# A change to a kernel

A Trainium2 kernel in raw Bass. Each change is traced through the code before it is run; then its result is given, and at the end why.

## The inputs

From the reference program:

~~~python
kernel_name = 'mk_adj_preln_d2_adj_512_28f7ba'
~~~

The reference program's inputs, by name, type and shape:

~~~text
x: float32 [128, 128, 512]
adj: float32 [128, 128]
L0_gnn_b: float32 [128]
L1_gnn_Wq: float32 [512, 512]
L1_gnn_bq: float32 [512]
L1_gnn_Wk: float32 [512, 512]
L1_gnn_bk: float32 [512]
L1_gnn_Wv: float32 [512, 512]
L1_gnn_bv: float32 [512]
~~~

## The kernel

This version passes the check below. Parts that the changes do not touch are left out, as marked.

~~~python
from contextlib import ExitStack
import numpy as np
import concourse.bass as bass
from concourse import mybir
ALU = mybir.AluOpType
ACT = mybir.ActivationFunctionType
F32 = mybir.dt.float32
F16 = mybir.dt.float16
U32 = mybir.dt.uint32
AX = mybir.AxisListType
P = 128
H, HD = 8, 64
GROUP = 4
RING = 8
X_RING, Y_RING = 10, 4
H_SCALE = 2.0 ** 11
W_SCALE = 2.0 ** 14
P_SCALE = 2.0 ** -21
BIAS_SHARE = 2.0 ** -8
EXP_BITS = 0x7F800000
UP_BITS = float((2 * 127 + 14) << 23)
PEAK_FLOOR = 2.0 ** -32
LOAD_AHEAD, MOMENTS_AHEAD, NORM_AHEAD, TURN_AHEAD, PREP_AHEAD = 7, 6, 5, 5, 2
ATTN_BEHIND, OUT_BEHIND, STORE_BEHIND = 5, 6, 7
V_BEHIND, V_OUT_BEHIND, Y_BEHIND, BV_BEHIND = 5, 6, 6, 4
HT_GROUPS = 3
FIRST_PART = 2
WARM_PRODUCTS = (32, 40, 20)
def graph_layers(nc, x, adj, b0, wq, bq, wk, bk, wv, bv, out):
    B, N, D = x.shape
    assert N == P and D == H * HD and B % (2 * GROUP) == 0 and ATTN_BEHIND % 2 == 1
    KC = D // P
    VW = HD + 1
    VP = HD + 2
    with ExitStack() as ctx:
        def sb(name, shape, dt=F32):
            return ctx.enter_context(nc.sbuf_tensor(name, shape, dt))
        def ps(name, shape, dt=F32):
            return ctx.enter_context(nc.psum_tensor(name, shape, dt))
        def sem(name):
            return ctx.enter_context(nc.semaphore(name))
# ... lines 42 to 46 left out
        w_raw = sb("w_raw", [P, 3, KC, D])
        w16 = sb("w16", [P, 3, 2, KC, D], F16)
        bias_rows = sb("bias_rows", [2 * KC + 1, P])
        bias_cols = sb("bias_cols", [P, 2 * KC + 1])
        bv_rows = sb("bv_rows", [P, D])
        peak = sb("peak", [P, 4])
        peak_all = sb("peak_all", [P, 4])
        pow2 = sb("pow2", [P, 4])
        up = sb("up", [P, 4])
        down = sb("down", [P, 4])
        undo = sb("undo", [P, 3])
        redo = sb("redo", [P, 3])
        score_scale = sb("score_scale", [P, 1])
        peak_floor = sb("peak_floor", [P, 4])
        bqk_peak = sb("bqk_peak", [P, 2])
        w_peak = sb("w_peak", [P, 4])
        q_peaks = sb("q_peaks", [P, KC])
        bqk_up = sb("bqk_up", [P, 2, KC])
        minus_half = sb("minus_half", [P, 1])
        eps = sb("eps", [P, 1])
        plus_minus = sb("plus_minus", [P, 2])
        x_in = sb("x_in", [P, X_RING, D])
        x1 = sb("x1", [P, RING, D])
        y = sb("y", [P, Y_RING, D])
        stats = sb("stats", [P, 2, 6])
        mean_var = sb("mean_var", [P, 2, 2])
        var_eps = sb("var_eps", [P, 2, 1])
        inv_std = sb("inv_std", [P, 2, 1])
        h_mul = sb("h_mul", [P, 2, 2])
# ... lines 76 to 88 left out
        probsT = sb("probsT", [P, 2, 2, H, P], F16)
        scaled_sum = sb("scaled_sum", [P, 2, H // 2])
        out_scale = sb("out_scale", [P, GROUP, 2, H // 2])
        proj = ps("proj", [P, 4, 512])
        O_HIGH, AV_BANK = 2, 3
        sc = ps("sc", [P, 4, 512])
        QK_BANKS = (1, 0)
        o_low = proj[:, 1:O_HIGH + 1, 0:H // 2 * VW].rearrange("p t (h e) -> p t h e", e=VW)
        o_late = sc[:, 0:2, 0:H // 2 * VW].rearrange("p t (h e) -> p t h e", e=VW)
        o_last = sc[:, 2:4, 0:H // 2 * VW].rearrange("p t (h e) -> p t h e", e=VW)
        FIRST_BANKS = (proj[:, AV_BANK, :], sc[:, 0, :], sc[:, 1, :], sc[:, 2, :], sc[:, 3, :], proj[:, AV_BANK, :], proj[:, O_HIGH, :])
        FIRST_FREE = (0, 0, 0, 0, 0, 1, 0)
        TURN_BANKS = (proj[:, 0, :], proj[:, 1, :], sc[:, 3, :], sc[:, 1, :])
        BIAS_BANK = sc[:, 2, 0:2 * KC + 1]
        peak_rows = proj[:, O_HIGH, :].rearrange("p (i n) -> p i n", n=P)
        x_loaded = [sem(f"x_loaded{i}") for i in range(X_RING)]
        y_stored = [sem(f"y_stored{i}") for i in range(Y_RING)]
        adj_loaded, bv_loaded, bias_loaded = sem("adj_loaded"), sem("bv_loaded"), sem("bias_loaded")
        bias_turned, bias_cols_done = sem("bias_turned"), sem("bias_cols_done")
        w_loaded = [sem(f"w_loaded{j}") for j in range(3)]
        q_loaded = [sem(f"q_loaded{c}") for c in range(KC)]
        ident_step, pool_const = sem("ident_step"), sem("pool_const")
        peak_done, peak_rows_ready, peak_all_done, scale_step, scale_done = (
            sem("peak_done"), sem("peak_rows_ready"), sem("peak_all_done"), sem("scale_step"), sem("scale_done"))
        floor_done, q_peaks_done = sem("floor_done"), sem("q_peaks_done")
        w_peak_done, down_done, undo_done, redo_done, bias_done, score_scale_done = (
            sem("w_peak_done"), sem("down_done"), sem("undo_done"), sem("redo_done"), sem("bias_done"), sem("score_scale_done"))
        mask_done, adjT_ready, heads_done, rests_done = sem("mask_done"), sem("adjT_ready"), sem("heads_done"), sem("rests_done")
        bn_done, mv_done, norm_step, norm_done = sem("bn_done"), sem("mv_done"), sem("norm_step"), sem("norm_done")
        h32_done, h_head_done, h_rest_done = sem("h32_done"), sem("h_head_done"), sem("h_rest_done")
        turned, ident16_done = sem("turned"), sem("ident16_done")
        hT_first = [sem(f"hT_first{i}") for i in range(GROUP)]
        hT_done = [sem(f"hT_done{i}") for i in range(GROUP)]
        a_ready, a_evac = sem("a_ready"), sem("a_evac")
# ... lines 123 to 132 left out
        def wait(eng, s, count):
            if not isinstance(count, int) or count > 0:
                eng.wait_ge(s, count)
        def in_range(base, k):
            return not isinstance(base, int) or 0 <= base + k < B
        def qk_place(k, u, part):
            return qkT[:, k // GROUP % 2, part, u // KC, u % KC, :, :].rearrange("p g n -> p (g n)")
        MATRICES = (3, 0, 1, 2)
        BY_SCALAR = (B - 6, B - 5, B - 4, B - 3, B - 2)
        bqk = bias_cols[:, 0:2 * KC].rearrange("p (j c) -> p j c", c=KC)
        b0_col = bias_cols[:, 2 * KC:2 * KC + 1]
        HEAD_ORDER = tuple(range(0, H, 2)) + tuple(range(1, H, 2))
        def wait_transposed(eng, k):
            if k < GROUP:
                eng.wait_ge(hT_first[k], 1)
            else:
                eng.wait_ge(hT_done[k % GROUP], 4 * (k - k % GROUP))
        def adjacency_bank(m):
            return FIRST_BANKS[m] if m < len(FIRST_BANKS) else proj[:, AV_BANK, :]
        def v_bank(m):
            return proj[:, QK_BANKS[1] if m >= B - V_BEHIND and m % 2 else AV_BANK, :]
        def last_heads(half):
            return slice(H // 2 * half, H // 2 * half + H // 2)
        def probs_bank(half):
            return proj[:, AV_BANK if half == 0 else QK_BANKS[1], :].bitcast(F16)
        def score_banks(m):
            return sc[:, 2 * (m % 2):2 * (m % 2) + 2, :]
        def masked(m):
            return score_banks(m).rearrange("p t (h n) -> p (t h) n", n=P)
        def last16(part):
            return h16[:, part, :, :].rearrange("p t (h n) -> p (t h) n", n=P)
        def lastT(part):
            return h16[:, GROUP // 2 + part, :, :].rearrange("p t (h n) -> p (t h) n", n=P)
        def half_place(k, u, part, e):
            c = 2 * (u % KC) + e
            return qkT[:, k // GROUP % 2, part, c // KC, c % KC, u // KC * 2:u // KC * 2 + 2, :].rearrange("p g n -> p (g n)")
        def half_pair(k, u, part):
            c = 2 * (u % KC)
            return qkT[:, k // GROUP % 2, part, c // KC, c % KC:c % KC + 2, u // KC * 2:u // KC * 2 + 2, :].rearrange("p c g n -> p c (g n)")
        def o_view(m):
            return o_late if m in (B - 4, B - 2) else o_last if m == B - 1 else o_low
        def group_T(k):
            return hT[:, k // GROUP % HT_GROUPS, :, :, k % GROUP, :].rearrange("p s c n -> p (s c) n")
# ... lines 176 to 178 left out
            def load(base, k):
                if in_range(base, k):
                    wait(sp, xc_done, base + k - X_RING + 1)
                    sp.dma_start(x_in[:, k % X_RING, :], x[base + k, :, :]).then_inc(x_loaded[k % X_RING], 16)
            def store(base, k):
                if in_range(base, k):
                    sp.wait_ge(y_done, base + k + 1)
                    sp.dma_start(out[base + k, :, :], y[:, (base + k) % Y_RING, :]).then_inc(y_stored[(base + k) % Y_RING], 16)
# ... lines 187 to 199 left out
            def transpose(base, k):
                if in_range(base, k):
                    m = base + k
                    sp.wait_ge(h_rest_done, m + 1)
                    wait(sp, qk_ready, 2 * (m - m % GROUP - (HT_GROUPS - 1) * GROUP))
                    wait(sp, v_ready, m + 1 - HT_GROUPS * GROUP)
                    sp.dma_start_transpose(
                        group_T(k),
                        h16[:, k % 4, :, :].rearrange("p s n -> p (s n)")).then_inc(hT_done[k % GROUP], 16)
# ... lines 209 to 214 left out
            def slot(base, k):
                if k + LOAD_AHEAD >= X_RING:
                    load(base, k + LOAD_AHEAD)
                transpose(base, k + TURN_AHEAD)
                store(base, k - STORE_BEHIND)
                transpose_probs(base, k - ATTN_BEHIND if k < B - 2 else k - ATTN_BEHIND + 1)
                if k == B - 3:
                    transpose_probs(base, k - ATTN_BEHIND + 1)
# ... lines 223 to 226 left out
            def store_summed(i):
                m = BY_SCALAR[i]
                sp.wait_ge(y_summed, i + 1)
                sp.dma_start(out[m, :, :], y[:, m % Y_RING, :]).then_inc(y_stored[m % Y_RING], 16)
            def store_last():
                sp.wait_ge(y_done, B - len(BY_SCALAR))
                sp.dma_start(out[B - 1, :, :], y[:, (B - 1) % Y_RING, :]).then_inc(y_stored[(B - 1) % Y_RING], 16)
# ... lines 234 to 241 left out
            store_last()
            store_summed(4)
            for k in range(Y_RING):
                sp.wait_ge(y_stored[k], 16 * (B // Y_RING))
        @block.gpsimd
        def _(pool):
            pool.memset(ident[:, :], 0.0).then_inc(ident_step, 1)
            pool.memset(minus_half[:, :], -0.5).then_inc(pool_const, 1)
            pool.memset(eps[:, :], 1e-5).then_inc(pool_const, 1)
            pool.memset(plus_minus[:, 0:1], H_SCALE).then_inc(pool_const, 1)
            pool.memset(plus_minus[:, 1:2], -H_SCALE).then_inc(pool_const, 1)
            pool.memset(peak_floor[:, 2:4], PEAK_FLOOR).then_inc(floor_done, 1)
            pool.wait_ge(ident_step, 1)
            pool.affine_select(out=ident[:, :], in_=ident[:, :], compare_op=ALU.not_equal, fill=1.0, base=0,
                               pattern=[[-1, P]], channel_multiplier=1).then_inc(ident_step, 1)
            pool.wait_ge(pool_const, 4)
            def norm_scales(base, k):
                if in_range(base, k):
                    r = k % 2
                    m = base + k
                    pool.wait_ge(mv_done, m + 1)
                    pool.tensor_tensor(var_eps[:, r, :], mean_var[:, r, 1:2], eps[:, :], ALU.add).then_inc(norm_step, 1)
                    pool.wait_ge(norm_step, 3 * m + 1)
                    pool.tensor_tensor(inv_std[:, r, :], var_eps[:, r, :], minus_half[:, :],
                                       ALU.pow).then_inc(norm_step, 1)
                    pool.wait_ge(norm_step, 3 * m + 2)
                    wait(pool, h_head_done, m - 1)
                    wait(pool, h32_done, m - 1)
                    pool.tensor_tensor(h_mul[:, r, :], inv_std[:, r, :].to_broadcast([P, 2]), plus_minus[:, :],
                                       ALU.mult).then_inc(norm_step, 1)
                    pool.wait_ge(norm_step, 3 * m + 3)
                    pool.tensor_tensor(h_add[:, r, :], mean_var[:, r, 0:1], h_mul[:, r, 1:2],
                                       ALU.mult).then_inc(norm_done, 1)
            def rest(base, k):
                if in_range(base, k):
                    pool.wait_ge(h32_done, base + k + 1)
                    pool.wait_ge(h_head_done, base + k + 1)
                    if in_range(base, k - 4):
                        pool.wait_ge(a_ready, base + k - 3)
                        wait_transposed(pool, base + k - 4)
                    pool.tensor_tensor(h16[:, k % 4, 1, :], h32[:, k % 2, :], h16[:, k % 4, 0, :],
                                       ALU.subtract).then_inc(h_rest_done, 1)
            def add_bv(base, k):
                if in_range(base, k):
                    m = base + k
                    pool.wait_ge(xc_done, m + 1)
                    pool.tensor_tensor(x1[:, k % RING, :], x1[:, k % RING, :], bv_rows[:, :], ALU.add).then_inc(x1_done, 1)
            def qk_rest(base, k, u):
                if in_range(base, k):
                    count = 2 * (base + k) + u % 2 + 1
                    pool.wait_ge(qk_evac, count)
                    pool.wait_ge(qk_head_done, count)
                    pool.tensor_tensor(qk_place(k, u, 1), qk32[:, u % 2, :], qk_place(k, u, 0),
                                       ALU.subtract).then_inc(qk_rest_done, 1)
# ... lines 296 to 300 left out
                                   ALU.subtract).then_inc(qk_rest_done, 1)
            def probs_rest(base, k):
                if in_range(base, k):
                    pool.wait_ge(probs_head_done, base + k + 1)
                    pool.wait_ge(probs_done, base + k + 1)
                    pool.tensor_tensor(probs16[:, k % 2, 1, :, :], probs[:, :, :], probs16[:, k % 2, 0, :, :],
                                       ALU.subtract).then_inc(probs_rest_done, 1)
            norm_scales(0, 0)
            norm_scales(0, 1)
            rest(0, 0)
            norm_scales(0, 2)
            rest(0, 1)
            norm_scales(0, 3)
            rest(0, 2)
            rest(0, 3)
            norm_scales(0, 4)
            norm_scales(0, 5)
            pool.wait_ge(bv_loaded, 16)
            assert (NORM_AHEAD, MOMENTS_AHEAD) == (5, 6)
            def early_slot(base, k):
                u = 2 * (k % GROUP)
                qk_rest(base, k, u)
                if k == 0:
                    rest(base, 4)
                elif k == 1:
                    norm_scales(base, 7)
                else:
                    rest(base, k + NORM_AHEAD)
                qk_rest(base, k, u + 1)
                if k == 0:
                    rest(base, 5)
                    norm_scales(base, 6)
                elif k == 1:
                    rest(base, 6)
                else:
                    norm_scales(base, k + MOMENTS_AHEAD)
                add_bv(base, k - BV_BEHIND)
            def slot(base, k):
                u = 2 * (k % GROUP)
                rest(base, k + NORM_AHEAD)
                qk_rest(base, k, u)
                norm_scales(base, k + MOMENTS_AHEAD)
                probs_rest(base, k - ATTN_BEHIND)
                qk_rest(base, k, u + 1)
                add_bv(base, k - BV_BEHIND)
# ... lines 346 to 362 left out
            def add_x1(i):
                m = BY_SCALAR[i]
                pool.wait_ge(x1_done, m + 1)
                pool.wait_ge(y_scaled, i + 1)
                pool.tensor_tensor(y[:, m % Y_RING, :], y[:, m % Y_RING, :], x1[:, m % RING, :], ALU.add).then_inc(y_summed, 1)
# ... lines 368 to 385 left out
        def _(act):
            def normalise(base, k):
                if in_range(base, k):
                    m = base + k
                    act.wait_ge(norm_done, m + 1)
                    wait(act, h_rest_done, m - 1)
                    if in_range(base, k - 4):
                        act.wait_ge(a_ready, m - 3)
                        wait_transposed(act, base + k - 4)
                    args = dict(scale=h_mul[:, k % 2, 0:1], bias=h_add[:, k % 2, :])
                    nc.scalar.activation(h32[:, k % 2, :], x_in[:, k % X_RING, :], ACT.Relu, **args).then_inc(h32_done, 1)
                    nc.scalar.activation(h16[:, k % 4, 0, :], x_in[:, k % X_RING, :], ACT.Relu, **args).then_inc(h_head_done, 1)
            def qk_out(base, k, u):
                if in_range(base, k):
                    count = 2 * (base + k) + u % 2 + 1
                    if isinstance(base, int) and base == 0 and k % GROUP % 2 == 0 and k < GROUP:
                        act.wait_ge(bias_done, u // KC + 1)
                    act.wait_ge(qk_ready, count)
                    place = proj[:, QK_BANKS[u % 2], :]
                    bias = bqk_up[:, u // KC, u % KC:u % KC + 1]
                    nc.scalar.activation(qk_place(k, u, 0), place, ACT.Identity, scale=P_SCALE, bias=bias).then_inc(qk_head_done, 1)
                    wait(act, qk_rest_done, count - 2)
                    nc.scalar.activation(qk32[:, u % 2, :], place, ACT.Identity, scale=P_SCALE, bias=bias).then_inc(qk_evac, 1)
            def qk_out_half(k, u):
# ... lines 410 to 417 left out
                for e in range(2):
                    last = nc.scalar.activation(qk32[:, u % 2, 2 * P * e:2 * P * e + 2 * P], proj[:, QK_BANKS[u % 2], 2 * P * e:2 * P * e + 2 * P],
                                                ACT.Identity, scale=P_SCALE, bias=bqk_up[:, c // KC, c % KC + e:c % KC + e + 1])
                last.then_inc(qk_evac, 1)
# ... lines 422 to 444 left out
            def add_c(base, k):
                if in_range(base, k):
# ... lines 447 to 449 left out
                    nc.scalar.activation(x1[:, k % RING, :], x_in[:, k % X_RING, :], ACT.Identity, bias=c_col[:, k % RING, :]).then_inc(xc_done, 1)
            def w_head(j, batch, parts=range(KC)):
                act.wait_ge(scale_done, batch + 1)
                for c in parts:
                    nc.scalar.activation(w16[:, j, 0, c, :], w_raw[:, j, c, :], ACT.Identity, scale=up[:, j:j + 1]).then_inc(heads_done, 1)
            act.dma_start(bias_rows[0:KC, :], bq.rearrange("(c p) -> c p", p=P)).then_inc(bias_loaded, 16)
            act.dma_start(bias_rows[KC:2 * KC, :], bk.rearrange("(c p) -> c p", p=P)).then_inc(bias_loaded, 16)
            act.dma_start(bias_rows[2 * KC:2 * KC + 1, :], b0.rearrange("(c p) -> c p", p=P)).then_inc(bias_loaded, 16)
            normalise(0, 0)
            act.wait_ge(scale_done, 1)
            act.wait_ge(adjT_ready, 1)
            nc.scalar.activation(adjT[:, 0, :], proj[:, AV_BANK, 0:P], ACT.Identity, scale=up[:, 3:4]).then_inc(heads_done, 1)
            def turn_out(k):
                act.wait_ge(turned, k + 1)
                nc.scalar.activation(group_T(k), TURN_BANKS[k].bitcast(F16).rearrange("p (c n) -> p c n", n=P),
                                     ACT.Copy).then_inc(hT_first[k], 1)
            for k in range(1, GROUP):
                normalise(0, k)
            w_head(0, 1)
            turn_out(2)
            act.wait_ge(bias_cols_done, 1)
            def early_slot(base, k):
                u = 2 * (k % GROUP)
                qk_out(base, k, u)
                if k == 0:
                    normalise(base, 4)
                elif k == 1:
                    normalise(base, 5)
                    w_head(1, 2, (2, 3))
                else:
                    normalise(base, k + NORM_AHEAD)
                qk_out(base, k, u + 1)
                if k == 0:
                    w_head(1, 2, (0, 1))
                elif k == 1:
                    normalise(base, 6)
                else:
                    for i in range(2 * k - 4, min(2 * k - 2, ATTN_BEHIND)):
                        c_of(base, i)
                        add_c(base, i)
            def slot(base, k):
                u = 2 * (k % GROUP)
                v_head(base, k - V_OUT_BEHIND)
                c_of(base, k)
                normalise(base, k + NORM_AHEAD)
                qk_out(base, k, u)
                exps(base, k - ATTN_BEHIND)
                qk_out(base, k, u + 1)
                add_c(base, k)
# ... lines 499 to 549 left out
        def _(dve):
            def stats_of(base, k):
                if in_range(base, k):
                    m = base + k
                    dve.wait_ge(x_loaded[k % X_RING], 16 * (m // X_RING) + 16)
                    nc.vector.bn_stats(stats[:, k % 2, :], x_in[:, k % X_RING, :]).then_inc(bn_done, 1)
            def moments_wait(base, k):
                if in_range(base, k):
                    dve.wait_ge(bn_done, base + k + 1)
                    wait(dve, norm_done, base + k - 1)
            def moments_of(base, k):
                if in_range(base, k):
                    nc.vector.bn_aggr(mean_var[:, k % 2, :], stats[:, k % 2, :]).then_inc(mv_done, 1)
            def adjacency_out(base, k):
                if in_range(base, k):
                    m = base + k
                    dve.wait_ge(a_ready, m + 1)
                    wait(dve, c_done, m - RING + 1)
                    rows = adjacency_bank(m)
                    nc.vector.tensor_reduce(a_max[:, k % RING, :], rows, AX.X, ALU.max).then_inc(a_evac, 1)
            def v_rest(base, k):
                if in_range(base, k):
                    dve.wait_ge(v_head_done, base + k + 1)
                    nc.vector.scalar_tensor_tensor(
                        v16[:, 1, k % GROUP, :, 0:HD],
                        v_bank(base + k).rearrange("p (h d) -> p h d", d=HD), P_SCALE,
                        v16[:, 0, k % GROUP, :, 0:HD], ALU.mult, ALU.subtract).then_inc(v_evac, 1)
            def softmax_masked(base, k):
                if in_range(base, k):
# ... lines 579 to 581 left out
                    nc.vector.scalar_tensor_tensor(masked(m), masked(m),
                                                   score_scale[:, :], mask8[:, :].unsqueeze(1).to_broadcast([P, H, P]),
                                                   ALU.mult, ALU.add).then_inc(masked_done, 1)
                    dve.wait_ge(masked_done, m + 1)
                    nc.vector.tensor_reduce(row_max[:, :], masked(m), AX.X, ALU.max).then_inc(max_done, 1)
            def softmax_shift(base, k):
                if in_range(base, k):
# ... lines 589 to 593 left out
            def out_scale_of(m, count):
# ... lines 595 to 599 left out
                nc.vector.tensor_scalar(scaled_sum[:, :, :], o_view(m)[:, :, :, HD], redo[:, 2:3], None,
                                        ALU.mult).then_inc(sum_done, 1)
                dve.wait_ge(sum_done, count)
                nc.vector.reciprocal(out_scale[:, m % GROUP, :, :], scaled_sum[:, :, :]).then_inc(out_scale_done, 1)
            def attention_out(base, k, count=None):
                if in_range(base, k):
                    m = base + k
# ... lines 607 to 618 left out
            def last_softmax(half):
# ... lines 620 to 622 left out
                nc.vector.scalar_tensor_tensor(masked(B - 1)[:, heads, :], masked(B - 1)[:, heads, :],
                                               score_scale[:, :], mask8[:, :].unsqueeze(1).to_broadcast([P, H // 2, P]),
                                               ALU.mult, ALU.add).then_inc(masked_done, 1)
                dve.wait_ge(masked_done, B + half)
                nc.vector.tensor_reduce(row_max[:, heads], masked(B - 1)[:, heads, :], AX.X, ALU.max).then_inc(max_done, 1)
                dve.wait_ge(max_done, B + half)
                dve.wait_ge(probs_done, B - 2)
# ... lines 630 to 640 left out
            def last_out(half, count):
# ... lines 642 to 645 left out
                nc.vector.tensor_scalar(scaled_sum[:, half, :], o_view(m)[:, half, :, HD], redo[:, 2:3], None,
                                        ALU.mult).then_inc(sum_done, 1)
                dve.wait_ge(sum_done, count)
                nc.vector.reciprocal(out_scale[:, m % GROUP, half, :], scaled_sum[:, half, :]).then_inc(out_scale_done, 1)
# ... lines 650 to 657 left out
                if half == 1:
                    last.then_inc(y_done, 1)
            def moments(k):
                stats_of(0, k)
                moments_wait(0, k)
                moments_of(0, k)
            def peak_of(j, parts):
                nc.vector.tensor_reduce(w_peak[:, j:j + 1], parts, AX.X, ALU.max, apply_absolute_value=True).then_inc(w_peak_done, 1)
            def floored(j, i):
                dve.wait_ge(w_peak_done, i + 1)
                nc.vector.scalar_tensor_tensor(peak[:, j:j + 1], peak_floor[:, j:j + 1], BIAS_SHARE, w_peak[:, j:j + 1],
                                               ALU.mult, ALU.max).then_inc(peak_done, 1)
            def w_peak_of(j, i):
                dve.wait_ge(w_loaded[j], 16)
                peak_of(j, w_raw[:, j, :, :].rearrange("p c n -> p (c n)"))
                floored(j, i)
            def scales_of(i):
                c = slice(MATRICES[i], MATRICES[i] + 1)
                dve.wait_ge(peak_rows_ready, i + 1)
                nc.vector.tensor_reduce(peak_all[:, c], peak_rows[:, i, :], AX.X, ALU.max).then_inc(peak_all_done, 1)
                dve.wait_ge(peak_all_done, i + 1)
                nc.vector.tensor_scalar(pow2[:, c].bitcast(U32), peak_all[:, c].bitcast(U32), EXP_BITS, None,
                                        ALU.bitwise_and).then_inc(scale_step, 1)
                dve.wait_ge(scale_step, i + 1)
                nc.vector.tensor_scalar(up[:, c].bitcast(U32), pow2[:, c].bitcast(U32), -1.0, UP_BITS,
                                        ALU.mult, ALU.add).then_inc(scale_done, 1)
                nc.vector.tensor_scalar(down[:, c], pow2[:, c], 1.0 / (W_SCALE * H_SCALE), None, ALU.mult).then_inc(down_done, 1)
            def projection_scales(j, i):
                dve.wait_ge(down_done, i + 1)
                nc.vector.tensor_scalar(undo[:, j:j + 1], down[:, j:j + 1], 1.0 / P_SCALE, None, ALU.mult).then_inc(undo_done, 1)
                dve.wait_ge(scale_done, i + 1)
                nc.vector.tensor_scalar(redo[:, j:j + 1], up[:, j:j + 1], H_SCALE * P_SCALE, None, ALU.mult).then_inc(redo_done, 1)
                if j < 2:
                    dve.wait_ge(redo_done, i)
                    nc.vector.tensor_scalar(bqk_up[:, j, :], bqk[:, j, :], redo[:, j:j + 1], None, ALU.mult).then_inc(bias_done, 1)
            def w_rest(j, i, parts=range(KC)):
                for c in parts:
                    dve.wait_ge(heads_done, 2 + KC * (i - 1) + c)
                    nc.vector.scalar_tensor_tensor(w16[:, j, 1, c, :], w_raw[:, j, c, :], up[:, j:j + 1],
                                                          w16[:, j, 0, c, :], ALU.mult, ALU.subtract).then_inc(rests_done, 1)
            def q_peak_of(c):
                dve.wait_ge(q_loaded[c], 16)
                nc.vector.tensor_reduce(q_peaks[:, c:c + 1], w_raw[:, 0, c, :], AX.X, ALU.max,
                                        apply_absolute_value=True).then_inc(q_peaks_done, 1)
            nc.vector.memset(v16[:, 0, :, :, HD:VW].rearrange("p g h e -> p (g h) e"), 1.0).then_inc(mask_done, 1)
            dve.wait_ge(ident_step, 2)
            nc.vector.tensor_copy(ident16[:, :], ident[:, :]).then_inc(ident16_done, 1)
            moments(0)
            dve.wait_ge(adj_loaded, 16)
            dve.wait_ge(floor_done, 1)
            peak_of(3, adj_sb[:, :])
            floored(3, 0)
            moments(1)
            scales_of(0)
            stats_of(0, 2)
            dve.wait_ge(bias_turned, 1)
            nc.vector.tensor_copy(bias_cols[:, :], BIAS_BANK).then_inc(bias_cols_done, 1)
            dve.wait_ge(bias_cols_done, 1)
            nc.vector.tensor_reduce(bqk_peak[:, :], bqk, AX.X, ALU.max, apply_absolute_value=True).then_inc(w_peak_done, 1)
            dve.wait_ge(w_peak_done, 2)
            nc.vector.tensor_scalar(peak_floor[:, 0:2], bqk_peak[:, :], PEAK_FLOOR, None, ALU.max).then_inc(floor_done, 1)
            dve.wait_ge(scale_done, 1)
            dve.wait_ge(heads_done, 1)
            nc.vector.scalar_tensor_tensor(adjT[:, 1, :], proj[:, AV_BANK, 0:P], up[:, 3:4], adjT[:, 0, :],
                                           ALU.mult, ALU.subtract).then_inc(rests_done, 1)
            moments_wait(0, 2)
            moments_of(0, 2)
            moments(3)
            q_peak_of(0)
            q_peak_of(1)
            q_peak_of(2)
            q_peak_of(3)
            dve.wait_ge(q_peaks_done, KC)
            dve.wait_ge(floor_done, 2)
            peak_of(0, q_peaks[:, :])
            floored(0, 2)
            def turn_out(k):
                dve.wait_ge(turned, k + 1)
                nc.vector.tensor_copy(group_T(k), TURN_BANKS[k].bitcast(F16).rearrange("p (c n) -> p c n", n=P)).then_inc(hT_first[k], 1)
            turn_out(0)
            scales_of(1)
            projection_scales(0, 1)
            turn_out(1)
            w_rest(0, 1, (0, 1))
            w_rest(0, 1, (2, 3))
            turn_out(3)
            w_peak_of(1, 3)
            moments(4)
            moments(5)
            adjacency_out(0, 0)
            scales_of(2)
            projection_scales(1, 2)
            w_rest(1, 2)
            moments(6)
            moments(7)
            adjacency_out(0, 1)
            dve.wait_ge(undo_done, 2)
            nc.vector.tensor_tensor(score_scale[:, :], undo[:, 0:1], undo[:, 1:2], ALU.mult).then_inc(score_scale_done, 1)
            dve.wait_ge(score_scale_done, 1)
            def slot(base, k):
                v_rest(base, k - V_OUT_BEHIND)
                softmax_masked(base, k - ATTN_BEHIND)
                if k % 2:
                    softmax_shift(base, k - ATTN_BEHIND)
                if k > ATTN_BEHIND - 2:
                    adjacency_out(base, k + PREP_AHEAD)
                if k % 2 == 0:
                    softmax_shift(base, k - ATTN_BEHIND)
                if k > 2:
                    stats_of(base, k + MOMENTS_AHEAD)
                    moments_wait(base, k + MOMENTS_AHEAD)
                    moments_of(base, k + MOMENTS_AHEAD)
                attention_out(base, k - Y_BEHIND)
            def softmax(k):
                softmax_masked(0, k)
                softmax_shift(0, k)
            for k in range(B - GROUP):
                if k == 2:
                    moments(k + MOMENTS_AHEAD)
                    w_peak_of(2, 4)
                if 0 < k < ATTN_BEHIND:
                    adjacency_out(0, k + 1)
                slot(0, k)
                if k == 3:
                    scales_of(3)
                    projection_scales(2, 3)
                    for c in range(KC):
                        nc.vector.tensor_scalar(w16[:, 2, 0, c, :], w_raw[:, 2, c, :], up[:, 2:3], None, ALU.mult).then_inc(heads_done, 1)
                    w_rest(2, 3)
                    dve.wait_ge(redo_done, 3)
                if k == 4:
                    nc.vector.tensor_scalar(mask8[:, :], adj_sb[:, :], 0.0, -8e9, ALU.is_equal, ALU.mult).then_inc(mask_done, 1)
                    dve.wait_ge(mask_done, 2)
            v_rest(0, B - 10)
# ... lines 792 to 824 left out
            last_out(1, B + 1)
        @block.tensor
        def _(pe):
            PAIRS = ((0, 0), (0, 1), (1, 0))
            def adjacency(base, k):
                if in_range(base, k):
                    pe.wait_ge(h_rest_done, base + k + 1)
                    m = base + k
                    wait(pe, a_evac, FIRST_FREE[m] if m < len(FIRST_FREE) else m)
                    wait(pe, v_evac, m - V_BEHIND - PREP_AHEAD)
                    if m == len(FIRST_BANKS) - 1:
                        pe.wait_ge(peak_all_done, len(MATRICES))
                    for i, (s, t) in enumerate(PAIRS):
                        last = nc.tensor.matmul(adjacency_bank(k), adjT[:, s, :], h16[:, k % 4, t, :],
                                                start=(i == 0), stop=(i == 2))
                    last.then_inc(a_ready, 1)
            def qk_chunk(base, k, u):
                if in_range(base, k):
                    if u == 0:
                        for i in range(GROUP):
                            wait_transposed(pe, base + k + i)
                    wait(pe, qk_evac, 2 * (base + k) - 1 + u % 2)
                    if u % 2 == 0:
                        wait(pe, y_low_done, base + k - Y_BEHIND)
                    j, col = u // KC, u % KC
                    for c in range(KC):
                        if k < GROUP and col <= 1:
                            pe.wait_ge(rests_done, 2 + j * KC + c)
                        for i, (s, t) in enumerate(PAIRS):
                            last = nc.tensor.matmul(proj[:, QK_BANKS[u % 2], :], w16[:, j, s, c, col * P:(col + 1) * P],
                                                    hT[:, k // GROUP % HT_GROUPS, t, c, :, :].rearrange("p g n -> p (g n)"),
                                                    start=(c == 0 and i == 0), stop=(c == KC - 1 and i == 2))
                    last.then_inc(qk_ready, 1)
            def qk_half(k, u):
                if u % KC == 0:
                    for i in range(2):
                        wait_transposed(pe, B - GROUP + u // KC * 2 + i)
                pe.wait_ge(qk_evac, 2 * k - 1 + u % 2)
                if u % 2 == 0:
                    pe.wait_ge(y_low_done, k - Y_BEHIND)
                for e in range(2):
                    j, col = (2 * (u % KC) + e) // KC, (2 * (u % KC) + e) % KC
                    for c in range(KC):
                        for i, (s, t) in enumerate(PAIRS):
                            last = nc.tensor.matmul(proj[:, QK_BANKS[u % 2], 2 * P * e:2 * P * e + 2 * P], w16[:, j, s, c, col * P:(col + 1) * P],
                                                    hT[:, k // GROUP % HT_GROUPS, t, c, u // KC * 2:u // KC * 2 + 2, :].rearrange("p g n -> p (g n)"),
                                                    start=(c == 0 and i == 0), stop=(c == KC - 1 and i == 2))
                last.then_inc(qk_ready, 1)
            def v_rows(base, k):
                if in_range(base, k):
                    m = base + k
                    if m < B - V_BEHIND:
                        wait(pe, v_evac, m)
                    else:
                        pe.wait_ge(v_evac, m - 1)
                        pe.wait_ge(qk_evac, 2 * B)
                    pe.wait_ge(a_evac, min(m + V_BEHIND + PREP_AHEAD + 1, B))
                    for c in range(KC):
                        if base + k == 0:
                            pe.wait_ge(rests_done, 2 + 2 * KC + c)
                        for i, (s, t) in enumerate(PAIRS):
                            last = nc.tensor.matmul(v_bank(m), hT[:, m // GROUP % HT_GROUPS, s, c, k % GROUP, :],
                                                    w16[:, 2, t, c, :], start=(c == 0 and i == 0),
                                                    stop=(c == KC - 1 and i == 2))
                    last.then_inc(v_ready, 1)
            def scores(base, k):
                if in_range(base, k):
                    m = base + k
                    pe.wait_ge(qk_rest_done, 2 * B - GROUP if B - GROUP <= m < B - 2 else 2 * (m - k % GROUP + GROUP))
                    wait(pe, shifted_done, m - 1)
                    if m < 2:
                        pe.wait_ge(a_evac, 2 * m + 3)
                    for c in range(KC):
                        for i, (s, t) in enumerate(PAIRS):
                            for half in range(2):
                                rows = slice(half * HD, half * HD + HD)
                                last = nc.tensor.matmul(score_banks(m)[:, half, c * P:(c + 1) * P],
                                                        qkT[rows, k // GROUP % 2, s, 0, c, k % GROUP, :],
                                                        qkT[rows, k // GROUP % 2, t, 1, c, k % GROUP, :],
                                                        start=(i == 0), stop=(i == 2))
                    last.then_inc(s_ready, 1)
            def probs_times_v(base, k):
                if in_range(base, k):
                    m = base + k
                    pe.wait_ge(probsT_done[k % 2], (m - k % 2) * 8 + 16)
                    pe.wait_ge(v_evac, m + 1)
                    wait(pe, qk_evac, min(2 * (m + OUT_BEHIND) + 1, 2 * B))
                    if m == 0:
                        pe.wait_ge(a_evac, len(FIRST_BANKS))
                    if m <= B - 6:
                        wait(pe, y_done, m)
                    elif m == B - 4:
                        pe.wait_ge(shifted_done, B - 1)
                    else:
                        pe.wait_ge(y_scaled, {B - 5: 1, B - 3: 2, B - 2: 3}[m])
                    for h in range(H):
                        for i, (s, t) in enumerate(PAIRS):
                            w = HD if t else VW
                            last = nc.tensor.matmul(o_view(m)[:, h % 2, h // 2, 0:w], probsT[:, k % 2, s, h % 2 * 4 + h // 2, :],
                                                    v16[:, t, k % GROUP, h, 0:w],
                                                    start=(i == 0), stop=(i == 2))
                    last.then_inc(o_ready, 1)
            def peak_to_rows(i):
                c = MATRICES[i]
                pe.wait_ge(peak_done, i + 1)
                nc.tensor.matmul(peak_rows[:, i, :], peak[:, c:c + 1].to_broadcast([P, P]), ident[:, :],
                                 start=True, stop=True).then_inc(peak_rows_ready, 1)
            pe.wait_ge(ident_step, 2)
            pe.wait_ge(adj_loaded, 16)
            nc.tensor.transpose(proj[:, AV_BANK, 0:P], adj_sb[:, :], ident[:, :]).then_inc(adjT_ready, 1)
            peak_to_rows(0)
            pe.wait_ge(bias_loaded, 48)
            nc.tensor.transpose(BIAS_BANK, bias_rows[:, :], ident[0:2 * KC + 1, 0:2 * KC + 1]).then_inc(bias_turned, 1)
            def turn(k):
                pe.wait_ge(h_rest_done, k + 1)
                for i in range(2 * KC):
                    last = nc.tensor.transpose(TURN_BANKS[k].bitcast(F16)[:, i * P:(i + 1) * P],
                                               h16[:, k, i // KC, i % KC * P:(i % KC + 1) * P], ident16[:, :])
                last.then_inc(turned, 1)
            def warm(i, bank):
                for _ in range(WARM_PRODUCTS[i]):
                    nc.tensor.matmul(bank, ident16[:, :], ident16[:, :], start=True, stop=True)
            pe.wait_ge(ident16_done, 1)
            warm(0, sc[:, 0, 0:P])
            pe.wait_ge(rests_done, 1)
            def first_chunk(part, rows):
                graphs = slice(part * FIRST_PART, part * FIRST_PART + FIRST_PART)
                for k in range(part * FIRST_PART, part * FIRST_PART + FIRST_PART):
                    wait_transposed(pe, k)
                for c in rows:
                    pe.wait_ge(rests_done, 2 + c)
                    for i, (s, t) in enumerate(PAIRS):
                        last = nc.tensor.matmul(proj[:, QK_BANKS[0], part * FIRST_PART * P:(part + 1) * FIRST_PART * P],
                                                w16[:, 0, s, c, 0:P],
                                                hT[:, 0, t, c, graphs, :].rearrange("p g n -> p (g n)"),
                                                start=(c == 0 and i == 0), stop=(c == KC - 1 and i == 2))
                if part == 1:
                    last.then_inc(qk_ready, 1)
            turn(0)
            adjacency(0, 0)
            warm(1, sc[:, 0, 0:P])
            peak_to_rows(1)
            turn(1)
            turn(2)
            warm(2, sc[:, 0, 0:P])
            turn(3)
            first_chunk(0, range(2))
            adjacency(0, 1)
            first_chunk(0, range(2, KC))
            first_chunk(1, range(KC))
            def slot(base, k):
                u = 2 * (k % GROUP)
                if k % 2:
                    scores(base, k - ATTN_BEHIND)
                    scores(base, k - ATTN_BEHIND + 1)
                if k > 0:
                    qk_chunk(base, k, u)
                adjacency(base, k + PREP_AHEAD)
                if k == 0:
                    peak_to_rows(2)
                if k == 3:
                    peak_to_rows(3)
                qk_chunk(base, k, u + 1)
                probs_times_v(base, k - OUT_BEHIND)
                v_rows(base, k - V_BEHIND)
            for k in range(B - GROUP):
                slot(0, k)
            k = B - 4
            qk_half(k, 0)
            scores(0, k - 4)
            adjacency(0, k + PREP_AHEAD)
            qk_half(k, 1)
            probs_times_v(0, k - OUT_BEHIND)
            v_rows(0, k - V_BEHIND)
            k = B - 3
            scores(0, k - 4)
            scores(0, k - 3)
            qk_half(k, 2)
            adjacency(0, k + PREP_AHEAD)
            qk_half(k, 3)
            probs_times_v(0, k - OUT_BEHIND)
# ... lines 1006 to 1019 left out
            def turn_last_probs(half):
                pe.wait_ge(last_rest_done, half + 1)
                pe.wait_ge(v_evac, B - 1 + half)
                for i in range(H):
                    last = nc.tensor.transpose(probs_bank(half)[:, i * P:(i + 1) * P],
                                               last16(i // 4)[:, H // 2 * half + i % 4, :], ident16[:, :])
                last.then_inc(probs_turned, 1)
            def last_probs_times_v(half):
# ... lines 1028 to 1030 left out
                for c in range(H // 2):
                    for i, (s, t) in enumerate(PAIRS):
                        w = HD if t else VW
                        last = nc.tensor.matmul(o_last[:, half, c, 0:w], lastT(s)[:, H // 2 * half + c, :],
                                                v16[:, t, (B - 1) % GROUP, 2 * c + half, 0:w],
                                                start=(i == 0), stop=(i == 2))
# ... lines 1037 to 1053 left out
_INS = ["x", "adj", "L0_gnn_b", "L1_gnn_Wq", "L1_gnn_bq", "L1_gnn_Wk", "L1_gnn_bk", "L1_gnn_Wv", "L1_gnn_bv"]
def kernel(**inputs):
# ... lines 1056 to 1059 left out
    for name in _INS:
        a = np.ascontiguousarray(inputs[name])
        arrays[f"in_{name}"] = a
        args.append(nc.dram_tensor(f"in_{name}", a.shape, mybir.dt.from_np(a.dtype), kind="ExternalInput").ap())
    out = nc.dram_tensor("out_x", inputs["x"].shape, F32, kind="ExternalOutput").ap()
# ... lines 1065 to 1068 left out
~~~

## The check

Each version is built for the chip and then run in the instruction-level simulator with its race detector on. The run must end, and the outputs must be finite and agree with the reference within bounds. A version can fail by a data race, a semaphore race, a deadlock, NaN or inf, wrong values, a read of memory that it has not written, or a refusal by the build. The simulator fills memory that was never written with NaN and refuses most reads of bytes that still belong to an earlier tile. The race detector takes semaphore waits and drains, with what follows from them, as order. Queue order serves between TensorE's matmuls and transposes, except in the row-tile case below; on another engine it does not order a compute instruction's write after an earlier compute instruction's read, whatever the distance. It also counts as data races, when nothing orders them, two engines on one PSUM bank and 32-partition quadrant, reads included; two matmuls from different row tiles of one tiling mode into one bank and quadrant; and two Pool instructions in which different Q7 cores both read or both write the same 16 partitions, the cores being counted from each operand's start partition. A wait on an engine's compute instruction covers its earlier compute instructions. Most reads of SBUF or PSUM bytes last written under another tensor's name are refused, padding included.

## Change 1, to the kernel above

~~~diff
--- before.py
+++ after.py
@@ -25,7 +25,7 @@
 V_BEHIND, V_OUT_BEHIND, Y_BEHIND, BV_BEHIND = 5, 6, 6, 4
 HT_GROUPS = 3
 FIRST_PART = 2
-WARM_PRODUCTS = (32, 40, 20)
+WARM_PRODUCTS = (32, 16, 24)
 def graph_layers(nc, x, adj, b0, wq, bq, wk, bk, wv, bv, out):
     B, N, D = x.shape
     assert N == P and D == H * HD and B % (2 * GROUP) == 0 and ATTN_BEHIND % 2 == 1
@@ -60,7 +60,7 @@
         peak_floor = sb("peak_floor", [P, 4])
         bqk_peak = sb("bqk_peak", [P, 2])
         w_peak = sb("w_peak", [P, 4])
-        q_peaks = sb("q_peaks", [P, KC])
+        q_peaks = sb("q_peaks", [P, 2 * KC + 1])
         bqk_up = sb("bqk_up", [P, 2, KC])
         minus_half = sb("minus_half", [P, 1])
         eps = sb("eps", [P, 1])
@@ -251,6 +251,7 @@
             pool.memset(plus_minus[:, 0:1], H_SCALE).then_inc(pool_const, 1)
             pool.memset(plus_minus[:, 1:2], -H_SCALE).then_inc(pool_const, 1)
             pool.memset(peak_floor[:, 2:4], PEAK_FLOOR).then_inc(floor_done, 1)
+            pool.memset(q_peaks[:, 2 * KC:2 * KC + 1], PEAK_FLOOR * BIAS_SHARE).then_inc(floor_done, 1)
             pool.wait_ge(ident_step, 1)
             pool.affine_select(out=ident[:, :], in_=ident[:, :], compare_op=ALU.not_equal, fill=1.0, base=0,
                                pattern=[[-1, P]], channel_multiplier=1).then_inc(ident_step, 1)
@@ -310,8 +311,8 @@
             rest(0, 0)
             norm_scales(0, 2)
             rest(0, 1)
+            rest(0, 2)
             norm_scales(0, 3)
-            rest(0, 2)
             rest(0, 3)
             norm_scales(0, 4)
             norm_scales(0, 5)
@@ -328,8 +329,8 @@
                     rest(base, k + NORM_AHEAD)
                 qk_rest(base, k, u + 1)
                 if k == 0:
+                    norm_scales(base, 6)
                     rest(base, 5)
-                    norm_scales(base, 6)
                 elif k == 1:
                     rest(base, 6)
                 else:
@@ -463,24 +464,26 @@
                 act.wait_ge(turned, k + 1)
                 nc.scalar.activation(group_T(k), TURN_BANKS[k].bitcast(F16).rearrange("p (c n) -> p c n", n=P),
                                      ACT.Copy).then_inc(hT_first[k], 1)
-            for k in range(1, GROUP):
-                normalise(0, k)
+            normalise(0, 1)
+            normalise(0, 2)
             w_head(0, 1)
+            normalise(0, 3)
             turn_out(2)
             act.wait_ge(bias_cols_done, 1)
             def early_slot(base, k):
                 u = 2 * (k % GROUP)
                 qk_out(base, k, u)
-                if k == 0:
-                    normalise(base, 4)
-                elif k == 1:
+                if k == 1:
+                    w_head(1, 2, (2, 3))
                     normalise(base, 5)
-                    w_head(1, 2, (2, 3))
+                elif k == 0:
+                    pass
                 else:
                     normalise(base, k + NORM_AHEAD)
                 qk_out(base, k, u + 1)
                 if k == 0:
                     w_head(1, 2, (0, 1))
+                    normalise(base, 4)
                 elif k == 1:
                     normalise(base, 6)
                 else:
@@ -710,46 +713,46 @@
             moments(1)
             scales_of(0)
             stats_of(0, 2)
+            moments_wait(0, 2)
+            moments_of(0, 2)
             dve.wait_ge(bias_turned, 1)
+            nc.vector.tensor_scalar(q_peaks[:, KC:2 * KC], BIAS_BANK[:, 0:KC], BIAS_SHARE, None, ALU.mult).then_inc(q_peaks_done, 1)
             nc.vector.tensor_copy(bias_cols[:, :], BIAS_BANK).then_inc(bias_cols_done, 1)
-            dve.wait_ge(bias_cols_done, 1)
-            nc.vector.tensor_reduce(bqk_peak[:, :], bqk, AX.X, ALU.max, apply_absolute_value=True).then_inc(w_peak_done, 1)
-            dve.wait_ge(w_peak_done, 2)
-            nc.vector.tensor_scalar(peak_floor[:, 0:2], bqk_peak[:, :], PEAK_FLOOR, None, ALU.max).then_inc(floor_done, 1)
             dve.wait_ge(scale_done, 1)
             dve.wait_ge(heads_done, 1)
             nc.vector.scalar_tensor_tensor(adjT[:, 1, :], proj[:, AV_BANK, 0:P], up[:, 3:4], adjT[:, 0, :],
                                            ALU.mult, ALU.subtract).then_inc(rests_done, 1)
-            moments_wait(0, 2)
-            moments_of(0, 2)
-            moments(3)
             q_peak_of(0)
             q_peak_of(1)
             q_peak_of(2)
             q_peak_of(3)
-            dve.wait_ge(q_peaks_done, KC)
+            dve.wait_ge(q_peaks_done, KC + 1)
             dve.wait_ge(floor_done, 2)
-            peak_of(0, q_peaks[:, :])
-            floored(0, 2)
+            nc.vector.tensor_reduce(peak[:, 0:1], q_peaks[:, :], AX.X, ALU.max, apply_absolute_value=True).then_inc(peak_done, 1)
             def turn_out(k):
                 dve.wait_ge(turned, k + 1)
                 nc.vector.tensor_copy(group_T(k), TURN_BANKS[k].bitcast(F16).rearrange("p (c n) -> p c n", n=P)).then_inc(hT_first[k], 1)
             turn_out(0)
             scales_of(1)
+            moments(3)
+            turn_out(1)
+            w_rest(0, 1)
             projection_scales(0, 1)
-            turn_out(1)
-            w_rest(0, 1, (0, 1))
-            w_rest(0, 1, (2, 3))
+            dve.wait_ge(bias_cols_done, 1)
+            nc.vector.tensor_reduce(bqk_peak[:, :], bqk, AX.X, ALU.max, apply_absolute_value=True).then_inc(w_peak_done, 1)
             turn_out(3)
-            w_peak_of(1, 3)
+            dve.wait_ge(w_peak_done, 2)
+            nc.vector.tensor_scalar(peak_floor[:, 0:2], bqk_peak[:, :], PEAK_FLOOR, None, ALU.max).then_inc(floor_done, 1)
+            dve.wait_ge(floor_done, 3)
+            w_peak_of(1, 2)
             moments(4)
             moments(5)
             adjacency_out(0, 0)
             scales_of(2)
             projection_scales(1, 2)
-            w_rest(1, 2)
             moments(6)
             moments(7)
+            w_rest(1, 2)
             adjacency_out(0, 1)
             dve.wait_ge(undo_done, 2)
             nc.vector.tensor_tensor(score_scale[:, :], undo[:, 0:1], undo[:, 1:2], ALU.mult).then_inc(score_scale_done, 1)
@@ -774,7 +777,7 @@
             for k in range(B - GROUP):
                 if k == 2:
                     moments(k + MOMENTS_AHEAD)
-                    w_peak_of(2, 4)
+                    w_peak_of(2, 3)
                 if 0 < k < ATTN_BEHIND:
                     adjacency_out(0, k + 1)
                 slot(0, k)
@@ -947,15 +950,15 @@
             pe.wait_ge(ident16_done, 1)
             warm(0, sc[:, 0, 0:P])
             pe.wait_ge(rests_done, 1)
-            def first_chunk(part, rows):
+            def first_chunk(u, part, rows):
                 graphs = slice(part * FIRST_PART, part * FIRST_PART + FIRST_PART)
                 for k in range(part * FIRST_PART, part * FIRST_PART + FIRST_PART):
                     wait_transposed(pe, k)
                 for c in rows:
                     pe.wait_ge(rests_done, 2 + c)
                     for i, (s, t) in enumerate(PAIRS):
-                        last = nc.tensor.matmul(proj[:, QK_BANKS[0], part * FIRST_PART * P:(part + 1) * FIRST_PART * P],
-                                                w16[:, 0, s, c, 0:P],
+                        last = nc.tensor.matmul(proj[:, QK_BANKS[u], part * FIRST_PART * P:(part + 1) * FIRST_PART * P],
+                                                w16[:, 0, s, c, u * P:(u + 1) * P],
                                                 hT[:, 0, t, c, graphs, :].rearrange("p g n -> p (g n)"),
                                                 start=(c == 0 and i == 0), stop=(c == KC - 1 and i == 2))
                 if part == 1:
@@ -967,27 +970,28 @@
             turn(1)
             turn(2)
             warm(2, sc[:, 0, 0:P])
+            first_chunk(0, 0, range(2))
+            adjacency(0, 1)
+            first_chunk(0, 0, range(2, KC))
             turn(3)
-            first_chunk(0, range(2))
-            adjacency(0, 1)
-            first_chunk(0, range(2, KC))
-            first_chunk(1, range(KC))
+            first_chunk(1, 0, range(KC))
+            adjacency(0, 2)
+            first_chunk(0, 1, range(KC))
+            first_chunk(1, 1, range(KC))
+            peak_to_rows(2)
             def slot(base, k):
                 u = 2 * (k % GROUP)
                 if k % 2:
                     scores(base, k - ATTN_BEHIND)
                     scores(base, k - ATTN_BEHIND + 1)
-                if k > 0:
-                    qk_chunk(base, k, u)
+                qk_chunk(base, k, u)
                 adjacency(base, k + PREP_AHEAD)
-                if k == 0:
-                    peak_to_rows(2)
                 if k == 3:
                     peak_to_rows(3)
                 qk_chunk(base, k, u + 1)
                 probs_times_v(base, k - OUT_BEHIND)
                 v_rows(base, k - V_BEHIND)
-            for k in range(B - GROUP):
+            for k in range(1, B - GROUP):
                 slot(0, k)
             k = B - 4
             qk_half(k, 0)
~~~

### Trace

1. The hunks, in order.
 - `WARM_PRODUCTS` becomes (32, 16, 24): the number of warm matmuls into `sc[:, 0, 0:P]`.
 - `q_peaks` grows from 4 to 9 columns.
 - Pool: a new memset of `q_peaks[:, 8:9]`, with `floor_done` +1.
 - Pool: `rest(0, 2)` now precedes `norm_scales(0, 3)`. In early slot 0, `norm_scales(6)` precedes `rest(5)`.
 - ScalarE: `w_head(0, 1)` moves ahead of `normalise(0, 3)`. Early slots 0 and 1 reorder `normalise(4)`, `normalise(5)` and the `w_head(1, 2, ...)` parts.
 - VectorE: moments 2 and 3 move. The q bias enters `q_peaks[:, 4:8]` from `BIAS_BANK`. `peak[:, 0:1]` comes from one reduce. `bqk_peak` and `peak_floor[:, 0:2]` move later, and `w_peak_of` indices become 2 and 3.
 - TensorE: `first_chunk` takes u. `turn(3)` moves later, `adjacency(0, 2)` moves out of slot 0, `peak_to_rows(2)` moves, and the slot loop starts at 1.

2. The warm counts. The matmuls go to `sc` bank 0, whose next user is `adjacency(0, 1)` on the same queue, with `start=True` at i == 0. TensorE queue order serves here, so nothing changes.

3. `floor_done` and the new column. Pool raises it to 1 (`peak_floor[:, 2:4]`) and 2 (`q_peaks[:, 8:9]`). VectorE waits for 1 before `floored(3, 0)`. It waits for 2 before the reduce over `q_peaks[:, :]`, and only afterwards makes the third increment itself. Could the wait for 2 be met by something else? No: VectorE's own increment comes after that wait. Columns 0..3 come from `q_peak_of`, 4..7 from the scaled bias and 8 from the memset, so all nine are written.

4. The value of `peak[:, 0:1]`. Before, it was max(2^-8 * max(|bq|, 2^-32), |wq|). Now it is the absolute maximum of |wq|, bq * 2^-8 and 2^-32 * 2^-8. `BIAS_BANK[:, 0:KC]` holds the bq columns, because `bias_rows[0:KC]` comes from `bq`. The values match. `q_peaks_done` reaches 5 = `KC + 1`.

5. `w_peak_done` and `peak_done`. `peak_of(3)` gives 1, the bqk reduce gives 2 and the `wait_ge(w_peak_done, 2)` covers it. `w_peak_of(1, 2)` gives 3 and waits for 3; `w_peak_of(2, 3)` gives 4 and waits for 4. `peak_done` goes 1 (adjacency), 2 (q reduce), 3, 4, matching `peak_to_rows(i)`. `floored(1, 2)` reads `peak_floor[:, 1:2]` after `wait_ge(floor_done, 3)`. The counts agree.

6. `projection_scales(0, 1)` now precedes `wait_ge(bias_cols_done, 1)` while it reads `bqk` out of `bias_cols`. Is this same-engine read after write uncovered? The Trainium skill (its VectorE page) states that the DRAIN does not make such a read safe. However, `dve.wait_ge(q_peaks_done, KC + 1)` waits on VectorE instructions issued after the `bias_cols` copy, and a wait on an engine's compute instruction covers its earlier compute instructions. Covered.

7. Progress of the prologue.
 - `turn_out(0)` needs `turned` 1. `scales_of(1)` needs `peak_rows_ready` 2, from `peak_to_rows(1)` after `adjacency(0, 0)`.
 - `moments(3)` needs `norm_done` 2.
 - Pool's `rest(0, 2)` needs `normalise(0, 2)`, which needs `norm_done` 3; `norm_scales(0, 2)` precedes it.
 - `w_head(0, 1)` needs `scale_done` 2 and takes `heads_done` to 5. `w_rest(0, 1)` takes `rests_done` to 5.
 - TensorE passes `first_chunk(0, 0, range(2, KC))` and then `turn(3)`, which needs `h_rest_done` 4: `moments(3)`, `norm_scales(0, 3)`, `normalise(0, 3)`, `rest(0, 3)`. No cycle.
 - ScalarE in early slot 0: `w_head(1, 2, (0, 1))` needs `scale_done` 3, hence `peak_to_rows(2)`, which follows `first_chunk(1, 1, ...)`. Beyond the `rests_done` counts already met, that chunk needs only `hT_first` 2 and 3. `normalise(4)` then needs `norm_done` 5, already issued. Pool's `rest(4)` waits for it. No cycle.

8. Banks used by the moved TensorE work.
 - `QK_BANKS = (1, 0)`: `first_chunk(0, ...)` writes `proj` bank 1 and `first_chunk(1, ...)` writes `proj` bank 0. These are the banks of `turn(1)` and `turn(0)`. `wait_transposed(pe, 0)` and `(pe, 1)` wait for `hT_first[0]` and `hT_first[1]`, raised by the copies that empty them. Closed.
 - `adjacency(0, 1)` writes `FIRST_BANKS[1]` = `sc[:, 0, :]`, which held only warm products.
 - `adjacency(0, 2)` writes `FIRST_BANKS[2]` = `sc[:, 1, :]`. `TURN_BANKS[3]` is also `sc[:, 1, :]`.

9. Is there an order between `turn_out(3)` reading `sc` bank 1 and `adjacency(0, 2)` writing it? The new TensorE order is `turn(3)`, `first_chunk(1, 0, range(KC))`, `adjacency(0, 2)`, `first_chunk(0, 1, range(KC))`. The reader is VectorE's
 `nc.vector.tensor_copy(group_T(k), TURN_BANKS[k].bitcast(F16)...).then_inc(hT_first[k], 1)` with k = 3, which itself waits for `turned` 4. It can therefore start only once `turn(3)` has ended.
 Waits on TensorE between `turn(3)` and the write:
 - `first_chunk(1, 0)`: `hT_first[0]` >= 1, `hT_first[1]` >= 1, `rests_done` >= 2 to 5. All of these are raised by instructions issued before `turn_out(3)`; on VectorE `w_rest(0, 1)` stands ahead of it.
 - `adjacency(0, 2)`: `h_rest_done` >= 3, already met. `FIRST_FREE[2]` is 0, so `wait` emits nothing. The `v_evac` count is 2 - 5 - 2 = -5, so nothing is emitted.
 None of them waits for `hT_first[3]`. The first wait for it is in `first_chunk(0, 1, ...)`, one call too late.

10. Did the old order protect this? Previously `first_chunk(1, range(KC))` ran before slot 0, with `wait_transposed(pe, 2)` and `(pe, 3)`. `adjacency(0, 2)` in slot 0 therefore followed `hT_first[3]`. The move removed exactly that order. Moreover `turn_out(3)` and `adjacency(0, 2)` share all four quadrants of the bank. The skill's PSUM page says the hardware does not arbitrate between TensorE writes and VectorE reads of one bank and quadrant, and the check counts such a pair as a data race.

11. Can the timing hide it? The twelve matmuls of `first_chunk(1, 0)` delay the write, but only as elapsed time. VectorE must finish `projection_scales(0, 1)` and the bqk reduce before `turn_out(3)`, and no semaphore links these to TensorE. If the write lands first, graph 3's transposed h is overwritten with adjacency sums. The detector works on semaphore order, so it flags the pair either way.

12. Remaining places. `adjacency(0, 3)` in slot 1 writes `sc` bank 2, the `BIAS_BANK`. Its VectorE reads precede `w_rest(0, 1)`, for which TensorE has waited. `adjacency(0, 4)` writes `sc` bank 3, emptied by ScalarE's `turn_out(2)`, and `hT_first[2]` has been waited for by then. `peak_to_rows(2)` writes `proj` bank 2, whose earlier reads in `scales_of(1)` precede `scale_done` 2 and so `w_rest(0, 1)`. Dropping slot 0 loses nothing else, since `first_chunk(1, ...)` takes over its `qk_chunk(0, 0, 1)` and its probs and v indices are negative.

13. Weighing. Counts, values and progress hold. The certain fault is the unordered pair `turn_out(3)` (VectorE read) and `adjacency(0, 2)` (TensorE write) on `sc[:, 1, :]`. The forecast is a data race, with wrong values for graph 3 only a secondary effect.

Verdict before the run: it fails with a data race (chance of passing: 4 in 100).

### Result

The version failed with a data race.

~~~text
PsumBankConflict: PSUM bank conflict (core 0): DVE READ(sc) and the earlier PE WRITE(sc) both use PSUM bank 5, partitions 0-31, and nothing orders them: the earlier instruction is PE instruction #141 and engine DVE is only synchronized with PE instructions through #126.
Prior Instruction I-12788 :  PE Matmult out=[dt.float32@sc_set+512:[[2048, 128], [1, 512]]] in=[dt.float16@h16_set+2048:[[4096, 128], [1, 512]], dt.float16@adjT_set+128:[[256, 128], [1, 128]]] start_tensor_calc=False stop_tensor_calc=True tile_size=(128, 128) tile_position=(0, 0)  update:S[a_ready]++1
Current Instruction I-8385 : DVE TensorCopy wait:S[turned]>=4 out=[dt.float16@hT_set+384:[[12288, 128], [512, 8], [1, 128]]] in=[dt.float16@sc_set+1024:[[4096, 128], [1, 1024]]]  update:S[hT_first3]++1
~~~

## Trying a fix

Step 9 found it: PSUM bank 5 is `sc[:, 1, :]`, PE #141 is the last product of `adjacency(0, 2)`, and the DVE TensorCopy is `turn_out(3)`, synchronized only through #126 by `turned` >= 4. The adjacency products must follow the `hT_first[3]` wait.

~~~diff
--- before.py
+++ after.py
@@ -976,6 +976,6 @@
             turn(3)
             first_chunk(1, 0, range(KC))
+            first_chunk(0, 1, range(KC))
             adjacency(0, 2)
-            first_chunk(0, 1, range(KC))
             first_chunk(1, 1, range(KC))
             peak_to_rows(2)
~~~

`first_chunk(0, 1, range(KC))` waits for `hT_first[3]`, so the copy out of `sc` bank 1 has ended before `adjacency(0, 2)` writes there. `a_ready` keeps its order and `qk_ready` its count. The chunk needs no result of graph 2's adjacency, so no cycle arises. The main risk is a second fault among the many reordered prologue calls; their printed counts, banks and scale reads hold when followed through. Chance of passing: 88 in 100.

The patched version passed the check.

The run confirms that the bank-5 pair is now ordered and that it hid no second fault in the check; the patched version was not run on a chip. The patch cures the fault. It gives up only the place of `adjacency(0, 2)` before `first_chunk(0, 1, range(KC))`; the rest of the reordering stays. A `pe.wait_ge(hT_first[3], 1)` just before `adjacency(0, 2)` would be another place to mend.

## Why change 1 failed

The rule, one bank and quadrant for one engine at a time unless ordered, comes from the check and the Trainium skill's PSUM page. In the passing kernel `first_chunk(1, range(KC))` waited for graphs 2 and 3 before slot 0 issued `adjacency(0, 2)`.

A chip would likely be harmed (not run): nothing holds the write back, and the page reports wrong reads or status 1004 for a collision; an early write destroys graph 3's transpose.

The trace in hindsight. The forecast was right, and steps 9 and 10, which hold, decided it. The result lists the TensorE write as the earlier of the two, so the simulator reached the pair in the order of step 11's case of the write landing first; the wrong values themselves were not shown. The patched version passed with only the call order changed. Nothing in the finding rested on left-out lines.

To carry over. When instructions are moved ahead of another call on the same queue, list the semaphore waits that the overtaken call supplied, and check the memory that the moved instructions access, PSUM by bank and quadrant, for a conflicting access on another engine that only those waits ordered.
